# A change to a kernel

A Trainium2 kernel in raw Bass. Each change is traced through the code before it is run; then its result is given, and at the end why.

## The inputs

From the reference program:

~~~python
kernel_name = 'mk_lm_tower_d2_tok_ids256_r4_7c9a2e'
~~~

The reference program's inputs, by name, type and shape:

~~~text
x: int32 [64, 256]
L0_tok_emb_table: float32 [256, 64]
L0_tok_W1: float32 [64, 128]
L0_tok_b1: float32 [64]
L0_tok_W2: float32 [64, 64]
L0_tok_b2: float32 [64]
L0_tok_gamma: float32 [64]
L0_tok_beta: float32 [64]
L0_attn_x_mix: float32 [6, 64]
L0_attn_W_r: float32 [64, 64]
L0_attn_W_k: float32 [64, 64]
L0_attn_W_v: float32 [64, 64]
L0_attn_W_o: float32 [64, 64]
L0_attn_A_w: float32 [64, 64]
L0_attn_B_w: float32 [64, 64]
L0_attn_b_w: float32 [64]
L0_attn_A_a: float32 [64, 64]
L0_attn_B_a: float32 [64, 64]
L0_attn_b_a: float32 [64]
L0_attn_A_g: float32 [64, 128]
L0_attn_B_g: float32 [128, 64]
L0_attn_k_k: float32 [64]
L0_attn_k_a: float32 [64]
L0_attn_r_k: float32 [64]
L0_attn_gn_w: float32 [64]
L0_attn_gn_b: float32 [64]
L0_ffn_gamma: float32 [64]
L0_ffn_beta: float32 [64]
L0_ffn_Wr: float32 [64, 8]
L0_ffn_br: float32 [8]
L0_ffn_W1: float32 [8, 64, 128]
L0_ffn_b1: float32 [8, 128]
L0_ffn_W2: float32 [8, 128, 64]
L0_ffn_b2: float32 [8, 64]
L1_attn_qkv_w: float32 [64, 192]
L1_attn_qkv_b: float32 [192]
L1_attn_proj_w: float32 [64, 64]
L1_attn_proj_b: float32 [64]
L1_ffn_W_gat: float32 [64, 16]
L1_ffn_att_src: float32 [4, 4]
L1_ffn_att_dst: float32 [4, 4]
L1_ffn_b_gat: float32 [16]
L1_ffn_ln_gamma: float32 [16]
L1_ffn_ln_beta: float32 [16]
L1_ffn_W1: float32 [4, 64, 128]
L1_ffn_b1: float32 [4, 128]
L1_ffn_W2: float32 [4, 128, 64]
L1_ffn_b2: float32 [4, 64]
L1_ffn_edge_index: int32 [2, 262144]
~~~

## The kernel

This version passes the check below. Parts that the changes do not touch are left out, as marked.

~~~python
from contextlib import ExitStack
import numpy as np
import concourse.bass as bass
from concourse import mybir
ALU=mybir.AluOpType; ACT=mybir.ActivationFunctionType; AX=mybir.AxisListType
F32=mybir.dt.float32; I32=mybir.dt.int32; U32=mybir.dt.uint32; BF16=mybir.dt.bfloat16
P=128; D=64; M=16384; NT=M//P; EPS=1e-5
HALVES=[(0,slice(0,D)),(1,slice(D,P))]
GI=16
AI=32
T=256; C=64; NC=T//C; LANES=2; ITERS=64//2//LANES
DECAY=-0.6065306597126334
PE_STEPS="xg h0 proj glin vtok zz ss BKt At gtk bon G1 G2 L p2 x2 p4 x4 p8 x8 EE MKV E2 Z0 Z1 W W1T Sp0 O0 U1 Sp1 O1 U2 Sp2 O2 U3 O3 yT wo".split()
ACT_STEPS="h0s xs V th za sgt tw ta sq e1 e2 e3 lnk rn BKs Ats gts bons p2s p4s p8s EEs MKVs E2s Z0s W1Ts S1 S2 S3 Os osq lnv rstd yTs".split()
DVE_STEPS="oneh sg w cs cm a kq ssm kn A R b0 B t1 kp K rk g1 g2 l o d1 d2 d4 d8 Z1 W U1 U2 U3 mu oc var on gw gb bv ob og h".split()
COLS="b_w b_a k_k k_a r_k mr mw mk mv ma mg b_w2 b_a2 nk_a".split()
A_STEPS=dict(pe="xT qkv sc PT pv oT pj".split(), act="xs xTs q ex PTs oTs".split(), dve="kb vb mx sb sm rc on h".split())
G_STEPS=dict(pe="xT hg".split(), act="xs xTs hgs".split(), dve="ms rs md rd".split())
Y_STEPS=dict(pe=["h0","h1","y0","h2","y1","h3","y2","y3"], act=[f"g{e}" for e in range(4)], dve=["b0","b1"])
NE=262144; EC=NE//P
RC=EC
CW=64; NCH=RC//CW; NB=3; FPC=2
OOB=float(1<<20)
BIG=1e30
ROW=24
KBIAS=0x20000000
LOC=11; XL=7
class Lane:
    def __init__(self,banks,pe,act,dve,first):
        self.ps=banks; self.pe=pe; self.act=act; self.dve=dve; self.first=first
def merge_at(j,half):
    start=sum(14+i for i in range(1,j))
    return (start+1+(half*(1+j)))%2
def network():
    steps=[("x",1<<b,1<<lv if lv<LOC else 0) for lv in range(1,LOC+1) for b in range(lv-1,-1,-1)]
    for j in range(1,XL+1):
        steps+=[("sign",j,0),("move",2*j-1,0)]+[("x",16<<b,0) for b in range(j-1,-1,-1)]
        steps+=[("move",2*j,0)]+[("x",1<<b,0) for b in range(LOC-1,-1,-1)]
    return steps
def prog(nc, x, embT_d, w1T_d, tb1_d, w2T_d, rows_d, proj_d, wv_d, ag_d, lora_d, bg_d, wo_d, cols_d,
         gam_d, wr_d, br_d, w1_d, b1_d, w2_d, b2_d, qkv_d, proj1_d, wg_d, att_d, lw1_d, lb1_d, lw2_d, lb2_d, fin_d, edges, out):
    with ExitStack() as ctx:
        sb=lambda n,s,d=F32: ctx.enter_context(nc.sbuf_tensor(n,s,d))
        pt=lambda n,s,d=F32: ctx.enter_context(nc.psum_tensor(n,s,d))
        sem=lambda n: ctx.enter_context(nc.semaphore(n))
        dram=lambda n,s,d=F32: nc.dram_tensor(n,s,d,kind="Internal").ap()
        xTd=dram("xT_d",(32*D,512)); tbl=dram("node_table",(M,ROW)); yd=dram("expert_out",(M,4*D))
        keys_d=dram("sorted_keys",(NE,)); sort_d=dram("sort_exchange",(NE,)); piv_d=dram("row_pivots",(P,RC//64)); first_d=dram("row_firsts",(P,))
        ep_d=dram("end_positions",(M+1,)); gd=dram("expert_gates",(4,8,8,512)); ad_e=dram("edge_dst_terms",(NE,4)); sums_d=dram("sums_sorted",(NE,ROW))
        H=sb("h_res",[P,NT,D]); ident=sb("ident",[P,P]); ones_f=sb("ones_f",[P,P])
        A0=0; C0=12164; D0=31620; TOTAL=42300; S0=TOTAL-2*RC
        arena=sb("arena",[P,TOTAL])
        def bump(off,end):
            at=[off]
            def take(shape,dt=F32):
                n=int(np.prod(shape)); n=n if dt!=BF16 else (n+1)//2
                v=arena[:,at[0]:at[0]+n]; at[0]+=n
                assert at[0]<=end,(at[0],end)
                if dt!=F32: v=v.bitcast(dt)
                if len(shape)==2: v=v.rearrange("p (a b) -> p a b",b=shape[1])
                if len(shape)==3: v=v.rearrange("p (a b c) -> p a b c",b=shape[1],c=shape[2])
                return v
            take.at=at
            return take
        PS=[pt(f"bank{k}",[P,512]) for k in range(8)]
# ... lines 66 to 89 left out
        graw=front([2,P]); gx=front([2,P]); gsf=front([2,P])
        lora=front([2,P]); bg=front([D]); wo=front([2,D])
        cols=front([len(COLS)]); rows=front([5,D])
        onesblk=front([P])
        tab=front([2,2*D]); tm=front([2,D]); tst=front([4])
        embT=front([256])[0:D]; w1T=front([D])[0:D]; w2T=front([D])[0:D]; tb1=front([1])[0:D]; hT=front([256])[0:D]
        mg1=front([2,D]); mg2=front([2,D]); ml=front([2,D]); i64=front([D])
# ... lines 97 to 101 left out
        L=[]
        for l in range(LANES):
            B=Lane(PS[4*l:4*l+4],sem(f"pe_step_{l}"),sem(f"act_step_{l}"),sem(f"dve_step_{l}"),1); L.append(B)
            B.ld=sem(f"tokens_loaded_{l}"); B.tk=front([512],I32)
            B.oneh=front([2,512]); B.x=front([257]); B.h0=front([4,D]); B.th=front([T]); B.za=front([T])
            B.sg=front([2,T]); B.w=front([T]); B.a=front([T]); B.cs=front([T]); B.e1=front([T])
            B.e2=front([T]); B.e3=front([T]); B.kq=front([T]); B.kp=front([T])
            B.rk=front([T]); B.b0=front([T]); B.AR=front([4,2,D]); B.B=front([T]); B.K=front([T]); B.V=front([4,D])
            B.gt=front([4,D]); B.bon=front([4]); B.BK=front([2,4,D]); B.YA=front([4,2,D]); B.g1=front([4,2,D])
            B.g2=front([4,2,D]); B.lo=front([2,4,D]); B.pp=front([2,4,D]); B.p4=front([2,4,D]); B.p8=front([4,D])
            B.dta=front([4,D]); B.dtb=front([4,D]); B.EE=front([2,4,D]); B.E2=front([4,D]); B.Z0=front([4,2,D])
            B.Z1=front([4,2,D]); B.Wy=front([4,2,D]); B.W1T=front([4,D]); B.U=front([4,D]); B.S=front([4,D])
            B.O=front([4,D]); B.oc=front([4,D]); B.osq=front([4,D]); B.st=front([4,4]); B.yT=front([T])
            B.sq=B.osq.rearrange("p c d -> p (c d)"); B.rn=B.yT; B.cm=B.O.rearrange("p c d -> p (c d)")
        s_w=sem("weights_loaded"); s_c=sem("masks_ready"); s_cb=sem("masks_copied"); s_prep=sem("weights_ready");
        s_t=sem("table_matmul"); s_ta=sem("table_act"); s_tt=sem("table_ready"); s_out=sem("out_stored"); s_z=sem("zeros_ready"); s_g=sem("pool_chain")
        col=lambda n: cols[:,COLS.index(n):COLS.index(n)+1]
        STEPS=dict(pe=PE_STEPS,act=ACT_STEPS,dve=DVE_STEPS)
        def mk(eng,me):
            def wait(l,i,*names):
                for e,st,sm in (("pe",PE_STEPS,L[l].pe),("act",ACT_STEPS,L[l].act),("dve",DVE_STEPS,L[l].dve)):
                    at=[st.index(nm.split(":")[1]) for nm in names if nm.split(":")[0]==e]
                    if at: eng.wait_ge(sm,i*len(st)+max(at)+(2 if e=="dve" else 1))
                if me=="pe": nc.tensor.ldweights(zero_b[:,:],tile_position=(0,0))
            return wait
        def c4(t): return t.rearrange("p (c t) -> p c t",c=4)
        halves=HALVES
        s_mc=sem("layer_masks_ready")
# ... lines 130 to 136 left out
        xn=bump(C0,D0)([NT,D])
        sq=bump(C0+8192,D0)([NT,D])
        lst=sb("ln_stat",[P,4,NT])
        s_la=sem("norm_to_act"); s_lb=sem("norm_from_act"); s_lc=sem("norm_log")
        def lanes(pref,n,banks,first=0):
            return [Lane(PS[l*banks:(l+1)*banks],sem(f"{pref}_pe_{l}"),sem(f"{pref}_act_{l}"),sem(f"{pref}_dve_{l}"),first) for l in range(n)]
        big=bump(A0,C0); xTa=big([NT//2,P])
        take=bump(C0+8192,D0)
        GC=NT//2; lgs=take([GC,8]); t8=take([GC,8]); q0=take([GC,8]); q1=take([GC,8]); lg2=take([GC,8])
        m1=take([GC]); m2=take([GC]); i1=take([GC]); dd0=take([GC]); w12=take([2,GC]); iom=take([8])
        wfa=take([NT+4,8]); gT=take([8,512])
        FL=[]
        for l in range(2):
            B=Lane(PS[4*l:4*l+4],None,None,None,0); FL.append(B)
# ... lines 151 to 157 left out
        AL=lanes("attn1",4,2,first=1); take=bump(C0+8192,D0)
        for B in AL:
            B.xs=take([D]); B.xT=take([P]); B.Q=take([P]); B.K=take([8,D]); B.V=take([2,D]); B.E=take([8,D])
            B.PT=take([4,P]); B.mx=take([8]); B.rs=take([8]); B.o=take([D]); B.oT=take([P])
        GL=lanes("gat",2,4,first=1); take=bump(C0+8192,D0)
        for B in GL:
            B.xs=take([4,D]); B.xT=take([512]); B.tm=take([4,16])
        YL=lanes("ffn1",2,4,first=1); take=bump(D0,D0+5130)
        for B in YL:
# ... lines 167 to 170 left out
        def need(eng,B,steps,i,*names,gate=False):
            for e,sm in (("pe",B.pe),("act",B.act),("dve",B.dve)):
                at=[steps[e].index(nm.split(":")[1]) for nm in names if nm.split(":")[0]==e]
                if at: eng.wait_ge(sm,i*len(steps[e])+max(at)+1+(B.first if e=="dve" else 0))
        def ended(eng,L,steps,iters):
            for B in L:
                for e,sm in (("pe",B.pe),("act",B.act),("dve",B.dve)):
                    eng.wait_ge(sm,iters*len(steps[e])+(B.first if e=="dve" else 0))
        def four(t): return t.rearrange("p (a b) -> p a b",a=4)
        fin=sb("final_rows",[P,3,16])
        GT=32; NG=NT//GT
        fa_=bump(C0,C0+8192)
        FS=[]
        for k in range(2):
            F=Lane(None,None,None,None,0); FS.append(F)
# ... lines 186 to 196 left out
        x4=xTd.rearrange("(n p) t -> p n t",p=D); y4=yd.rearrange("(n p) (q f) -> p n q f",p=P,q=2)
        @block.sync
        def _(sp):
# ... lines 200 to 224 left out
            for l in range(LANES):
                sp.wait_ge(L[l].ld,16*(ITERS+1))
                sp.wait_ge(L[l].dve,ITERS*len(DVE_STEPS)+1); sp.wait_ge(L[l].pe,ITERS*len(PE_STEPS)); sp.wait_ge(L[l].act,ITERS*len(ACT_STEPS))
            for dst,src in [(fgam,gam_d),(fwr,wr_d),(fbr,br_d),(fw1,w1_d),(fb1,b1_d),(fw2,w2_d)]:
                sp.dma_start(dst,src).then_inc(s_fw,16)
# ... lines 230 to 246 left out
            with nc.allow_non_contiguous_dma(reason="node order"):
                sp.dma_start(ep_d[1:M+1].rearrange("(t q) -> q t",q=P),endp[:,:]).then_inc(s_ep,16)
                sp.wait_ge(s_ep,32)
                sp.dma_start(startp[:,:],ep_d[0:M].rearrange("(t q) -> q t",q=P)).then_inc(s_epl,16)
            x4=xTd.rearrange("(n p) t -> p n t",p=D)
            t4=tbl.rearrange("(n p) f -> p n f",p=P)
            sp.wait_ge(s_zf,1)
            sp.dma_start(ad_e.rearrange("(p a b) f -> p a (b f)",p=P,a=16),zfill.unsqueeze(1).broadcast_to((P,16,512))).then_inc(s_zs,16)
            with sp.Fori(0,GI) as i:
                for l in range(2):
                    need(sp,GL[l],G_STEPS,i,"act:xTs")
                    sp.dma_start(x4[:,bass.ds(i*2+l,1),:],GL[l].xT[0:D].unsqueeze(1)).then_inc(s_xst[l],16)
                    need(sp,GL[l],G_STEPS,i,"dve:rd")
                    sp.dma_start(t4[:,bass.ds((i*2+l)*4,4),:],nodeG[:,bass.ds((i*2+l)*4,4),:]).then_inc(s_tst[l],16)
            ended(sp,GL,G_STEPS,GI)
            for l in range(2): sp.wait_ge(s_xst[l],16*GI); sp.wait_ge(s_tst[l],16*GI)
            def y_load(i):
                for l in range(2):
                    if i: need(sp,YL[l],Y_STEPS,i-1,"pe:h3")
                    sp.dma_start(YL[l].xT[0:D].unsqueeze(1),x4[:,i*2+l:i*2+l+1,:]).then_inc(s_xld[l],16)
            def y_store(i):
                for q in range(2):
                    for l in range(2):
                        need(sp,YL[l],Y_STEPS,i,f"dve:b{q}")
                        sp.dma_start(y4[:,(i*2+l)*4:(i*2+l)*4+4,q,:],four(YL[l].ys[:,q,:])).then_inc(s_yst[q][l],16)
# ... lines 272 to 283 left out
            def y_in(i,first):
                for b in range(2):
                    if not first: sp.wait_ge(s_yu,2*i+b-1)
                    sp.dma_start(yb[b],yv[:,bass.ds((i*2+b)*8,8),:]).then_inc(s_yl[b],16)
# ... lines 288 to 294 left out
        def _(pool):
            G=nc.gpsimd; n=[0]
            def lk(ins):
                n[0]+=1; ins.then_inc(s_g,1); pool.wait_ge(s_g,n[0])
# ... lines 299 to 308 left out
            lk(G.memset(raw[:,:,:],0.0))
            lk(G.memset(graw[:,:,:],0.0)); lk(G.memset(wo[:,:,:],0.0)); G.memset(lora[:,:,:],0.0).then_inc(s_z,1)
            pool.wait_ge(s_z,1)
            lk(G.iota(ip_i[:,:],pattern=[[P,2]],base=0,channel_multiplier=1))
# ... lines 313 to 315 left out
            lk(G.memset(flag.rearrange("p (c t) -> p c t",c=NC)[:,:,0:1],0.0))
            aff=lambda o,pat,mult,base,op: G.affine_select(out=o,in_=ones_f[0:o.shape[0],0:64] if len(o.shape)==2 and o.shape[1]==64 else ones_f[:,:],compare_op=op,fill=0.0,base=base,pattern=pat,channel_multiplier=mult)
            lk(aff(ident[:,:],[[1,P]],-1,0,ALU.is_equal))
            lk(aff(mrep[:,0,:],[[1,D]],-1,0,ALU.is_gt))
# ... lines 320 to 323 left out
            pool.wait_ge(s_c,1)
            for l in range(LANES): pool.wait_ge(L[l].ld,16*(ITERS+1))
            for l in range(LANES): pool.wait_ge(L[l].dve,ITERS*len(DVE_STEPS)+1); pool.wait_ge(L[l].pe,ITERS*len(PE_STEPS)); pool.wait_ge(L[l].act,ITERS*len(ACT_STEPS))
            G.memset(zfill,0.0).then_inc(s_zf,1)
            pool.wait_ge(s_i2,1)
# ... lines 329 to 345 left out
                for c in range(CW):
                    G.indirect_dma_start(out=rch[:,j%NB,c,:],out_offset=None,in_=tbl,
                        in_offset=bass.IndirectOffsetOnAxis(ap=gidx[:,j*CW+c:j*CW+c+1],axis=0)).then_inc(s_gat[j%NB],16)
            for k in range(NB): pool.wait_ge(s_sst[k],16*len(range(k,NCH,NB)))
            G.indirect_dma_start(out=fixr,out_offset=None,in_=sums_d,in_offset=bass.IndirectOffsetOnAxis(ap=fidx[:,0:1],axis=0)).then_inc(s_fg,16)
            pool.wait_ge(s_fw2,1)
            G.indirect_dma_start(out=sums_d,out_offset=bass.IndirectOffsetOnAxis(ap=fidx[:,0:1],axis=0),in_=fixr,in_offset=None).then_inc(s_fs,16)
            pool.wait_ge(s_fs,16)
            for t in range(NT):
                G.indirect_dma_start(out=ends[:,t,:],out_offset=None,in_=sums_d,in_offset=bass.IndirectOffsetOnAxis(ap=eidx[:,t:t+1],axis=0)).then_inc(s_eg[t//GT],16)
        @block.tensor
        def _(pe):
            mm=lambda o,a,b,st=True,sp_=True: nc.tensor.matmul(o,a,b,start=st,stop=sp_,skip_group_check=True)
            ps0=L[0].ps
            pe.wait_ge(s_w,16*16)
            mm(ps0[0][0:D,0:256],w1T[:,:],embT[:,:]).then_inc(s_t,1)
            pe.wait_ge(s_ta,1)
            for v in range(2):
                r=mm(ps0[1][:,v*D:(v+1)*D],hT[:,v*P:(v+1)*P],w2T[:,:])
            r.then_inc(s_t,1)
            pe.wait_ge(s_tt,1)
            pe.wait_ge(s_c,1)
            wait=mk(pe,"pe")
            def it(i):
                def step(fn):
                    for l in range(LANES):
                        B=L[l]
                        r=fn(l,B,lambda *n: wait(l,i,*n))
                        r.then_inc(B.pe,1)
                def xg(l,B,w):
                    w("dve:oneh")
                    for h,s in halves:
                        for v in range(2):
                            r=mm(B.ps[0][s,0:T],tab[:,v,0:D],B.oneh[:,v,h*T:(h+1)*T],v==0,v==1)
                    return r
                step(xg)
                def h0(l,B,w):
                    for t in range(4):
                        for v in range(2):
                            r=mm(B.ps[1][:,t*D:(t+1)*D],B.oneh[:,v,t*P:(t+1)*P],tab[:,v,D:2*D],v==0,v==1)
                    return r
                step(h0)
                def proj(l,B,w):
                    w("act:xs")
                    for q in range(4):
                        o=B.ps[q//2][:,(q%2)*T:(q%2+1)*T]
                        mm(o,wx[:,q,:],B.x[:,1:257],True,False); r=mm(o,ws[:,q,:],B.x[:,0:256],False,True)
                    return r
                step(proj)
                def glin(l,B,w):
                    for h,s in halves:
                        o=B.ps[2][:,h*T:(h+1)*T]
                        mm(o,gx[:,h,:],B.x[:,1:257],True,False); r=mm(o,gsf[:,h,:],B.x[:,0:256],False,True)
                    return r
                step(glin)
                def vtok(l,B,w):
                    for c in range(4):
                        for h,s in halves:
                            o=B.ps[3][s,c*D:(c+1)*D]
                            mm(o,B.x[s,1+c*D:1+c*D+D],vx[s,:],True,False); r=mm(o,B.x[s,c*D:c*D+D],vs[s,:],False,True)
                    return r
                step(vtok)
                def zz(l,B,w):
                    w("act:th","act:za")
                    mm(B.ps[1][:,0:T],lora[:,0,:],B.th[:,:]); return mm(B.ps[1][:,T:2*T],lora[:,1,:],B.za[:,:])
                step(zz)
                def ss(l,B,w):
                    w("act:sq","act:sgt")
                    return mm(B.ps[2][:,0:T],onesblk[:,:],B.sq[:,:])
                step(ss)
                def each(o,a,b,l,B):
                    for c in range(4):
                        for h,s in halves:
                            r=mm(o(c)[s],a(c)[s],b(c)[s])
                    return r
                def BKt(l,B,w):
                    w("act:tw","act:ta","dve:B","dve:K")
                    each(lambda c:B.ps[1][:,c*D:(c+1)*D],lambda c:B.B[:,c*D:(c+1)*D],lambda c:idh,l,B)
                    return each(lambda c:B.ps[1][:,T+c*D:T+(c+1)*D],lambda c:B.K[:,c*D:(c+1)*D],lambda c:idh,l,B)
                step(BKt)
                def At(l,B,w):
                    w("act:V","dve:A")
                    return each(lambda c:B.ps[3][:,c*D:(c+1)*D],lambda c:B.AR[:,c,0,:],lambda c:idh,l,B)
                step(At)
                def gtk(l,B,w):
                    w("dve:sg","dve:ssm")
                    for c in range(4):
                        for h,s in halves:
                            r=mm(B.ps[2][s,T+c*D:T+(c+1)*D],B.sg[:,h,c*D:(c+1)*D],bg[:,:])
                    return r
                step(gtk)
                def bon(l,B,w):
                    w("dve:rk","act:Ats")
                    for c in range(4):
                        for h,s in halves:
                            r=mm(B.ps[3][s,T+c:T+c+1],B.rk[s,c*D:(c+1)*D],col("r_k")[s])
                    return r
                step(bon)
                def G1(l,B,w):
                    w("dve:kq","dve:R","dve:rk")
                    return each(lambda c:B.ps[0][:,c*P:(c+1)*P],lambda c:B.B[:,c*D:(c+1)*D],lambda c:B.AR[:,c,:,:].rearrange("p a b -> p (a b)"),l,B)
                step(G1)
                def G2(l,B,w):
                    w("dve:ssm","act:gts")
                    return each(lambda c:B.ps[2][:,c*P:(c+1)*P],lambda c:B.K[:,c*D:(c+1)*D],lambda c:B.AR[:,c,:,:].rearrange("p a b -> p (a b)"),l,B)
                step(G2)
                def Lm(l,B,w):
                    w("act:BKs")
                    return each(lambda c:B.ps[1][:,c*D:(c+1)*D],lambda c:B.AR[:,c,0,:],lambda c:B.B[:,c*D:(c+1)*D],l,B)
                step(Lm)
                def p2(l,B,w):
                    w("dve:g1","dve:l","act:Ats","act:bons")
                    each(lambda c:B.ps[3][:,c*D:(c+1)*D],lambda c:B.g1[:,c,0,:],lambda c:B.lo[:,0,c,:],l,B)
                    return each(lambda c:B.ps[3][:,T+c*D:T+(c+1)*D],lambda c:B.lo[:,0,c,:],lambda c:B.g1[:,c,0,:],l,B)
                step(p2)
                def x2(l,B,w):
                    w("act:p2s","dve:d1")
                    return each(lambda c:B.ps[0][:,c*D:(c+1)*D],lambda c:B.pp[:,0,c,:],lambda c:B.dta[:,c,:],l,B)
                step(x2)
                def p4(l,B,w):
                    w("dve:g2")
                    each(lambda c:B.ps[2][:,c*D:(c+1)*D],lambda c:B.pp[:,1,c,:],lambda c:B.pp[:,0,c,:],l,B)
                    return each(lambda c:B.ps[2][:,T+c*D:T+(c+1)*D],lambda c:B.pp[:,0,c,:],lambda c:B.pp[:,1,c,:],l,B)
                step(p4)
                def x4(l,B,w):
                    w("act:p4s","dve:d2")
                    return each(lambda c:B.ps[0][:,T+c*D:T+(c+1)*D],lambda c:B.p4[:,0,c,:],lambda c:B.dtb[:,c,:],l,B)
                step(x4)
                def p8(l,B,w):
                    w("dve:o")
                    return each(lambda c:B.ps[1][:,c*D:(c+1)*D],lambda c:B.p4[:,1,c,:],lambda c:B.p4[:,0,c,:],l,B)
                step(p8)
                def x8(l,B,w):
                    w("act:p8s","dve:d4")
                    return each(lambda c:B.ps[1][:,T+c*D:T+(c+1)*D],lambda c:B.p8[:,c,:],lambda c:B.dta[:,c,:],l,B)
                step(x8)
                def EE(l,B,w):
                    w("dve:d8","act:p2s")
                    each(lambda c:B.ps[3][:,c*D:(c+1)*D],lambda c:B.dtb[:,c,:],lambda c:B.lo[:,1,c,:],l,B)
                    return each(lambda c:B.ps[3][:,T+c*D:T+(c+1)*D],lambda c:B.lo[:,1,c,:],lambda c:B.dtb[:,c,:],l,B)
                step(EE)
                def MKV(l,B,w):
                    return each(lambda c:B.ps[0][:,c*D:(c+1)*D],lambda c:B.g2[:,c,0,:],lambda c:B.V[:,c,:],l,B)
                step(MKV)
                def E2(l,B,w):
                    w("act:EEs","act:MKVs")
                    return each(lambda c:B.ps[0][:,T+c*D:T+(c+1)*D],lambda c:B.EE[:,0,c,:],lambda c:B.EE[:,1,c,:],l,B)
                step(E2)
                f2=lambda t: (lambda c: t[:,c,:,:].rearrange("p a b -> p (a b)"))
                def Z0(l,B,w):
                    w("act:MKVs")
                    return each(lambda c:B.ps[2][:,c*P:(c+1)*P],lambda c:B.dtb[:,c,:],f2(B.YA),l,B)
                step(Z0)
                def Z1(l,B,w):
                    w("act:Z0s","act:E2s")
                    return each(lambda c:B.ps[1][:,c*P:(c+1)*P],lambda c:B.E2[:,c,:],f2(B.Z0),l,B)
                step(Z1)
                def Wf(l,B,w):
                    w("dve:Z1")
                    return each(lambda c:B.ps[3][:,c*P:(c+1)*P],lambda c:B.EE[:,1,c,:],f2(B.Z1),l,B)
                step(Wf)
                def W1T(l,B,w):
                    w("dve:W")
                    return each(lambda c:B.ps[0][:,c*D:(c+1)*D],lambda c:B.Wy[:,c,1,:],lambda c:idh,l,B)
                step(W1T)
                uu=lambda B,c: (B.Wy[:,0,0,:] if c==0 else B.U[:,c,:])
                for c in range(4):
                    if c:
                        def U(l,B,w):
                            w("act:W1Ts",f"act:S{c}")
                            for h,s in halves: r=mm(B.ps[2][s,c*D:(c+1)*D],B.W1T[s,c,:],B.S[s,c,:])
                            return r
                        step(U)
                    if c<3:
                        def Sp(l,B,w):
                            if c: w(f"dve:U{c}")
                            for h,s in halves:
                                o=B.ps[1][s,c*D:(c+1)*D]
                                mm(o,B.BK[s,0,c,:],uu(B,c)[s],True,False)
                                r=mm(o,B.BK[s,1,c,:],B.V[s,c,:],False,c==0)
                                if c: r=mm(o,idh[s],B.S[s,c,:],False,True)
                            return r
                        step(Sp)
                    def Oc(l,B,w):
                        if c==3: w("dve:U3")
                        for h,s in halves:
                            o=B.ps[3][s,c*D:(c+1)*D]
                            mm(o,B.g1[s,c,1,:],uu(B,c)[s],True,False)
                            r=mm(o,B.g2[s,c,1,:],B.V[s,c,:],False,c==0)
                            if c: r=mm(o,B.AR[s,c,1,:],B.S[s,c,:],False,True)
                        return r
                    step(Oc)
                def yT(l,B,w):
                    w("dve:og")
                    return each(lambda c:B.ps[2][:,T+c*D:T+(c+1)*D],lambda c:B.oc[:,c,:],lambda c:idh,l,B)
                step(yT)
                def wof(l,B,w):
                    w("act:yTs")
                    for t in range(2):
                        r=mm(B.ps[0][:,T+t*P:T+(t+1)*P],B.yT[:,t*P:(t+1)*P],wo[:,:,:].rearrange("p h d -> p (h d)"))
                    return r
                step(wof)
            idh=i64
            with pe.Fori(0,ITERS) as i:
                it(i)
            for l in range(LANES): pe.wait_ge(L[l].dve,ITERS*len(DVE_STEPS)+1)
            pe.wait_ge(s_mc,1); pe.wait_ge(s_fw,16*10)
            def turned(g):
                pe.wait_ge(s_xn,g//8+1)
                if g>=2: pe.wait_ge(s_xs,g-1)
                for u in range(4): r=nc.tensor.transpose(PS[g%2][:,u*P:(u+1)*P],xn[:,8*g+2*u:8*g+2*u+2,:].rearrange("p a d -> p (a d)"),ident[:,:])
                r.then_inc(s_xt,1)
            def logits(g):
                pe.wait_ge(s_xs,g+1)
                for u in range(4):
                    for l,s in HALVES: r=mm(PS[(2,6)[g//8]+l][:,(4*(g%8)+u)*8:(4*(g%8)+u+1)*8],xTa[s,4*g+u,:],fwr[s,:])
                r.then_inc(s_lg,1)
            turned(0)
            for g in range(1,NK+1):
                if g<NK: turned(g)
                logits(g-1)
            for b in range(8):
                pe.wait_ge(s_gw,b//4+1)
                if b>=4: pe.wait_ge(s_ws,b-3)
                for k in range(4):
                    for u in range(4):
                        t=8*(2*b+k//2)+2*u+k%2
                        r=mm(PS[(4,5,0,1)[b%4]][32*k:32*k+32,u*P:(u+1)*P],wfa[:,t:t+4,:].rearrange("p a b -> p (a b)"),ident[:,:])
                r.then_inc(s_wt,1)
            pe.wait_ge(s_ws,8); pe.wait_ge(s_xs,NK)
            LAST=8*NK
            def hidden(l,n):
                B=FL[l]; s=HALVES[l][1]
                if n>=2: pe.wait_ge(B.ge,n-1)
                mm(B.ps[n%2][:,:],fw1[s,n%8,:],xTa[s,4*(n//8):4*(n//8)+4,:].rearrange("p u t -> p (u t)")).then_inc(B.h,1)
            def expert(l,n):
                B=FL[l]; e=n%8; k=n//8; q=e//2; m=5*k+(0,1,3,4)[q]
                if e%2==0:
                    if q<2 and k: pe.wait_ge(B.mu,4*k-1+q)
                    if q==2: pe.wait_ge(B.mu,4*k+2)
                    if q==3: pe.wait_ge(B.ha,k) if k else pe.wait_ge(B.mu,1)
                pe.wait_ge(B.ge,n+1)
                mm(B.ps[2+m%2][HALVES[(e%2)^l][1],:],fw2[:,e,:],B.hT[:,n%2,:]).then_inc(B.y,1)
            def back(l,k):
                B=FL[l]; m=5*(k+1)+2
                pe.wait_ge(B.ad,3*k+3); pe.wait_ge(B.mu,4*k+5 if k+1<NK else 4*NK)
                for u in range(4): r=mm(B.ps[2+m%2][:,u*D:(u+1)*D],B.acc[:,k%2,u*P:(u+1)*P],i2)
                r.then_inc(B.bk,1)
# ... lines 594 to 604 left out
            with pe.Fori(0,AI) as i:
                def step(fn,*names):
                    for B in AL:
                        need(pe,B,A_STEPS,i,*names)
                        fn(B).then_inc(B.pe,1)
                def xT(B):
                    pe.wait_ge(B.dve,i*len(A_STEPS["dve"])+1)
                    return mm(B.ps[0][0:D,0:P],B.xs,ident[:,:])
                step(xT,"act:xs")
                def qkv(B):
                    for h,s in HALVES:
                        w=slice(h*D,(h+1)*D)
                        mm(B.ps[0][s,P:P+D],aw[0:D+1,0:D],B.xT[0:D+1,w])
                        mm(B.ps[0][s,P+D:2*P],aw[0:D+1,D:2*D],B.xT[0:D+1,w])
                        for _,s2 in HALVES: r=mm(B.ps[0][s2,2*P+h*D:2*P+(h+1)*D],B.xT[0:D+1,w],aw[0:D+1,2*D:3*D])
                    return r
                step(qkv,"act:xTs")
                step(lambda B: mm(B.ps[1][:,:],B.Q,B.K.rearrange("p h j -> p (h j)")),"act:q","dve:kb")
                def PT(B):
                    for g in range(4): r=mm(B.ps[1][:,g*P:(g+1)*P],B.E[:,2*g:2*g+2,:].rearrange("p a b -> p (a b)"),ident[:,:])
                    return r
                step(PT,"act:ex","dve:sb")
                def pv(B):
                    for h,s in HALVES:
                        for g in range(4):
                            r=mm(B.ps[0][s,384+g*16:384+(g+1)*16],B.PT[:,g,h*D:(h+1)*D],B.V[:,h,g*16:(g+1)*16])
                    return r
# ... lines 632 to 635 left out
            with pe.Fori(0,GI) as i:
                def step(fn,*names):
                    for B in GL:
                        need(pe,B,G_STEPS,i,*names)
                        fn(B).then_inc(B.pe,1)
                def xT(B):
                    for t in range(4): r=mm(B.ps[0][0:D,t*P:(t+1)*P],B.xs[:,t,:],ident[:,:])
                    return r
                step(xT,"act:xs")
                def hg(B):
                    for t in range(4): r=mm(B.ps[1][:,t*16:(t+1)*16],B.xT[0:D,t*P:(t+1)*P],gw[0:D])
                    return r
                step(hg,"act:xTs")
            ended(pe,GL,G_STEPS,GI)
            with pe.Fori(0,GI) as i:
                def h(e,B): return mm(B.ps[e%2][:,:],lw1[0:D,e,:],B.xT[0:D])
                def y(e,B):
                    for t in range(4): r=mm(four(B.ps[2+e//2][:,:])[:,t,(e%2)*D:(e%2+1)*D],B.hT[:,e%2,t*P:(t+1)*P],lw2[:,e,:])
                    return r
                for k,e in [("h",0),("h",1),("y",0),("h",2),("y",1),("h",3),("y",2),("y",3)]:
                    for l,B in enumerate(YL):
                        if k=="h":
                            if e==0: pe.wait_ge(s_xld[l],16*i+16)
                            h(e,B).then_inc(B.pe,1)
                        else:
                            need(pe,B,Y_STEPS,i,f"act:g{e}")
                            if e==0: pe.wait_ge(B.dve,i*len(Y_STEPS["dve"])+1)
                            y(e,B).then_inc(B.pe,1)
            pe.wait_ge(s_ct,1)
            for k in range(3): r=nc.tensor.transpose(PS[0][0:20,k*P:(k+1)*P],rowx[:,k,:],ident[:,:])
            r.then_inc(s_cp,1)
            pe.wait_ge(s_ct,2)
            nc.tensor.transpose(PS[1][:,0:20],cS[0:20,0:P],ident[0:20,0:20])
            nc.tensor.transpose(PS[1][:,32:52],cM[0:20,0:P],ident[0:20,0:20]).then_inc(s_cp,1)
        @block.scalar
        def _(act):
            A=nc.scalar
            act.wait_ge(s_t,1)
            A.activation(hT[:,:],L[0].ps[0][0:D,0:256],ACT.Relu,bias=tb1[:,0:1]).then_inc(s_ta,1)
            for k in range(2):
                act.wait_ge(s_tv,k+1)
                A.activation(tst[:,0:2],tst[:,2:4],ACT.Ln).then_inc(s_ta,1)
                act.wait_ge(s_ta,2+2*k)
                A.activation(tst[:,0:2],tst[:,0:2],ACT.Exp,scale=-0.5).then_inc(s_ta,1)
            act.wait_ge(s_tt,1)
            wait=mk(act,"act")
            xr=x.rearrange("(j b) t -> j (b t)",b=2)
            for l in range(LANES): act.dma_start(L[l].tk[:,:],xr[l:l+1,:].broadcast_to((P,512))).then_inc(L[l].ld,16)
            def it(i):
                def step(fn,*need):
                    for l in range(LANES):
                        wait(l,i,*need)
                        fn(L[l]).then_inc(L[l].act,1)
                step(lambda B:A.copy(B.h0[:,:,:],B.ps[1][:,0:T].rearrange("p (c t) -> p c t",c=4)),"pe:h0")
                for l in range(LANES):
                    wait(l,i,"dve:oneh")
                    act.dma_start(L[l].tk[:,:],xr[bass.ds((i+1)*LANES+l,1),:].broadcast_to((P,512))).then_inc(L[l].ld,16)
                step(lambda B:A.copy(B.x[:,1:257],B.ps[0][:,0:T]),"pe:xg")
                step(lambda B:A.copy(B.V[:,:,:],c4(B.ps[3][:,0:T])),"pe:vtok")
                step(lambda B:A.activation(B.th[:,:],B.ps[1][:,0:T],ACT.Tanh),"pe:proj")
                step(lambda B:A.copy(B.za[:,:],B.ps[1][:,T:2*T]),"pe:proj")
                step(lambda B:A.activation(B.sg[:,:,:],B.ps[2][:,:].rearrange("p (h t) -> p h t",h=2),ACT.Tanh,scale=0.5),"pe:glin")
                step(lambda B:A.activation(B.w[:,:],B.ps[1][:,0:T],ACT.Tanh,scale=0.5,bias=col("b_w2")),"pe:zz")
                step(lambda B:A.activation(B.a[:,:],B.ps[1][:,T:2*T],ACT.Tanh,scale=0.5,bias=col("b_a2")),"pe:zz")
                step(lambda B:A.activation(B.sq[:,:],B.ps[0][:,T:2*T],ACT.Square,scale=col("k_k")),"pe:proj")
                step(lambda B:A.activation(B.e1[:,:],B.cs[:,:],ACT.Exp),"dve:cs")
                step(lambda B:A.activation(B.e2[:,:],B.cm[:,:],ACT.Exp),"dve:cm")
                step(lambda B:A.activation(B.e3[:,:],B.cs[:,:],ACT.Exp,scale=-1.0),"dve:cs")
                step(lambda B:A.activation(B.rn[:,:],B.b0[:,:],ACT.Ln,scale=float(2**30)),"dve:ssm")
                step(lambda B:A.activation(B.rn[:,:],B.rn[:,:],ACT.Exp,scale=-0.5,bias=lnb[:,0:1]),"act:lnk")
                step(lambda B:A.copy(B.BK[:,:,:,:],B.ps[1][:,:].rearrange("p (k c t) -> p k c t",k=2,c=4)),"pe:BKt")
                step(lambda B:A.copy(B.YA[:,:,1,:],c4(B.ps[3][:,0:T])),"pe:At")
                step(lambda B:A.copy(B.gt[:,:,:],c4(B.ps[2][:,T:2*T])),"pe:gtk")
                step(lambda B:A.copy(B.bon[:,:],B.ps[3][:,T:T+4]),"pe:bon")
                step(lambda B:A.copy(B.pp[:,:,:,:],B.ps[3][:,:].rearrange("p (k c t) -> p k c t",k=2,c=4)),"pe:p2")
                step(lambda B:A.copy(B.p4[:,:,:,:],B.ps[2][:,:].rearrange("p (k c t) -> p k c t",k=2,c=4)),"pe:p4")
                step(lambda B:A.copy(B.p8[:,:,:],c4(B.ps[1][:,0:T])),"pe:p8")
                step(lambda B:A.copy(B.EE[:,:,:,:],B.ps[3][:,:].rearrange("p (k c t) -> p k c t",k=2,c=4)),"pe:EE")
                step(lambda B:A.copy(B.YA[:,:,0,:],c4(B.ps[0][:,0:T])),"pe:MKV")
                step(lambda B:A.copy(B.E2[:,:,:],c4(B.ps[0][:,T:2*T])),"pe:E2")
                step(lambda B:A.copy(B.Z0[:,:,:,:],B.ps[2][:,:].rearrange("p (c a t) -> p c a t",a=2,c=4)),"pe:Z0")
                step(lambda B:A.copy(B.W1T[:,:,:],c4(B.ps[0][:,0:T])),"pe:W1T")
                for c in range(3):
                    step(lambda B:A.activation(B.S[:,c+1,:],B.ps[1][:,c*D:(c+1)*D],ACT.Copy,scale=B.e1[:,(c+1)*D-1:(c+1)*D]),f"pe:Sp{c}")
                step(lambda B:A.copy(B.O[:,:,:],c4(B.ps[3][:,0:T])),"pe:O3")
                step(lambda B:A.activation(B.osq[:,:,:],B.oc[:,:,:],ACT.Square),"dve:oc")
                step(lambda B:A.activation(B.st[:,:,2],B.st[:,:,1],ACT.Ln,scale=1.0/D,bias=lnb[:,1:2]),"dve:var")
                step(lambda B:A.activation(B.st[:,:,3],B.st[:,:,2],ACT.Exp,scale=-0.5),"act:lnv")
                step(lambda B:A.copy(B.yT[:,:],B.ps[2][:,T:2*T]),"pe:yT")
            with act.Fori(0,ITERS) as i:
                it(i)
            for l in range(LANES): act.wait_ge(L[l].dve,ITERS*len(DVE_STEPS)+1)
            for l in range(LANES): act.wait_ge(L[l].ld,16*(ITERS+1))
            nl=[0]
            def norm_act(k):
                for c in range(2):
                    h=slice(c*D,(c+1)*D)
                    nl[0]+=1; act.wait_ge(s_la,nl[0])
                    A.activation(sq[:,h,:],xn[:,h,:],ACT.Square).then_inc(s_lb,1)
                    nl[0]+=1; act.wait_ge(s_la,nl[0])
                    A.activation(lst[:,2,h],lst[:,1,h],ACT.Ln,scale=1.0/D,bias=eps[:,0:1]).then_inc(s_lc,1)
                    act.wait_ge(s_lc,nl[0]//2)
                    A.activation(lst[:,3,h],lst[:,2,h],ACT.Exp,scale=-0.5).then_inc(s_lb,1)
            norm_act(0); norm_act(1)
            act.wait_ge(s_fw,16*10)
            for g in range(NK):
                act.wait_ge(s_xt,g+1)
                A.activation(xTa[:,4*g:4*g+4,:].rearrange("p u t -> p (u t)"),PS[g%2][:,:],ACT.Identity,scale=fgam[:,0:1],bias=fgam[:,1:2]).then_inc(s_xs,1)
            for c in range(2):
                act.wait_ge(s_gd,c+1)
                A.activation(dd0,dd0,ACT.Tanh,scale=0.5).then_inc(s_gt,1)
                for b in range(4*c,4*c+4):
                    act.wait_ge(s_wt,b+1)
                    A.copy(gT[:,b,:],PS[(4,5,0,1)[b%4]][:,:]).then_inc(s_ws,1)
            for n in range(8*NK):
                for B in FL:
                    act.wait_ge(B.h,n+1)
                    if n>=2: act.wait_ge(B.y,n-1)
                    A.activation(B.hT[:,n%2,:],B.ps[n%2][:,:],ACT.Gelu,bias=fb1[:,n%8:n%8+1]).then_inc(B.ge,1)
            for B in FL: act.wait_ge(B.ha,NK)
            norm_act(2)
            s_=slice
            with act.Fori(0,AI) as i:
                def step(fn,*names):
                    for l,B in enumerate(AL):
                        need(act,B,A_STEPS,i,*names)
                        fn(B,l).then_inc(B.act,1)
                def xs(B,l):
                    return A.copy(B.xs.unsqueeze(1),xn[:,bass.ds(i*4+l,1),:])
                step(xs)
                step(lambda B,l:A.copy(B.xT[0:D],B.ps[0][0:D,0:P]),"pe:xT")
                def q(B,l):
                    A.copy(B.Q[0:D,0:D],B.ps[0][0:D,P:P+D]); return A.copy(B.Q[D:P,D:P],B.ps[0][D:P,P:P+D])
                step(q,"pe:qkv")
                step(lambda B,l:A.activation(B.E,B.E,ACT.Exp,scale=8**-0.5),"dve:sb")
                step(lambda B,l:A.copy(B.PT.rearrange("p a b -> p (a b)"),B.ps[1][:,:]),"pe:PT")
                step(lambda B,l:A.copy(B.oT[0:D],B.ps[0][0:D,0:P]),"pe:oT")
            ended(act,AL,A_STEPS,AI)
            norm_act(3)
            def gat(i,first):
                def step(fn,*names):
                    for l,B in enumerate(GL):
                        need(act,B,G_STEPS,i,*names)
                        fn(B,l).then_inc(B.act,1)
                step(lambda B,l:A.copy(B.xs,xn[:,bass.ds((i*2+l)*4,4),:]))
                def xTs(B,l):
                    if not first: act.wait_ge(s_xst[l],16*i)
                    return A.copy(B.xT[0:D],B.ps[0][0:D,:])
                step(xTs,"pe:xT")
                def hgs(B,l):
                    return A.copy(nodeG[:,bass.ds((i*2+l)*4,4),0:16],B.ps[1][:,0:D].rearrange("p (t f) -> p t f",t=4))
                step(hgs,"pe:hg")
            gat(0,True)
# ... lines 789 to 799 left out
            for k in range(2):
                act.wait_ge(s_ca,k+1)
                v=(cT[0:20,3:5,:] if k==0 else fixw)
                A.activation(v,v,ACT.Exp).then_inc(s_ce,1)
            for g in range(NG):
                F=FS[g%2]
# ... lines 806 to 814 left out
        def _(dve):
            V=nc.vector; n=[0]
            def lk(ins):
                n[0]+=1; ins.then_inc(s_v,1); dve.wait_ge(s_v,n[0])
# ... lines 819 to 830 left out
            dve.wait_ge(s_key,1)
            for l in range(LANES):
                V.memset(L[l].x[:,0:1],0.0)
            V.memset(lnb[:,0:1],float(15*np.log(2.0))); V.memset(lnb[:,1:2],D*1e-5)
# ... lines 835 to 840 left out
            for s in (slice(0,D),slice(D,P)):
# ... lines 842 to 845 left out
                lk(V.tensor_tensor(ml[s,0,:],mrep[:,2,:],mrep[:,3,:],ALU.mult))
                V.tensor_tensor(ml[s,1,:],mrep[:,2,:],ml[s,0,:],ALU.subtract) if s.start==0 else V.tensor_copy(ml[s,1,:],ml[0:D,1,:])
                lk(V.tensor_copy(tst[:,0:1],ip[:,0:1]))
            for q,m in enumerate(["mr","mk","mw","ma"]):
# ... lines 850 to 861 left out
            def norm(dst,k):
                lk(V.tensor_reduce(tst[:,2:4],h0,AX.X,ALU.add))
                lk(V.tensor_scalar(tst[:,2:4],tst[:,2:4],1.0/D,None,ALU.mult))
                lk(V.tensor_tensor(dst,h0,tst[:,2:4].unsqueeze(2).broadcast_to((P,2,D)),ALU.subtract))
                lk(V.tensor_tensor(tm[:,:,:],dst,dst,ALU.mult))
                lk(V.tensor_reduce(tst[:,2:4],tm[:,:,:],AX.X,ALU.add))
                V.tensor_scalar(tst[:,2:4],tst[:,2:4],1.0/D,EPS,ALU.mult,ALU.add).then_inc(s_tv,1)
                dve.wait_ge(s_ta,3+2*k)
                lk(V.tensor_tensor(dst,dst,tst[:,0:2].unsqueeze(2).broadcast_to((P,2,D)),ALU.mult))
# ... lines 871 to 880 left out
            NET=network(); at=[0]; hold=[0.0]; src=[0]; PASS=8
            thf=thr[:,:].bitcast(F32)
            def exchange(d,up):
                x,y=K[src[0]],K[1-src[0]]
                if not up:
                    x,y=(t.rearrange("p (b w d) -> p b w d",w=2,d=d) for t in (x,y))
                    V.tensor_tensor(y[:,:,0,:],x[:,:,0,:],x[:,:,1,:],ALU.min)
                    lk(V.tensor_tensor(y[:,:,1,:],x[:,:,0,:],x[:,:,1,:],ALU.max))
                else:
                    x,y=(t.rearrange("p (g u b w d) -> p g u b w d",u=2,b=up//(2*d),w=2,d=d) for t in (x,y))
                    for u in range(2):
                        V.tensor_tensor(y[:,:,u,:,0,:],x[:,:,u,:,0,:],x[:,:,u,:,1,:],ALU.max if u else ALU.min)
                        last=V.tensor_tensor(y[:,:,u,:,1,:],x[:,:,u,:,0,:],x[:,:,u,:,1,:],ALU.min if u else ALU.max)
                    lk(last)
            def below(t0,n,w,keys,c,out):
                lk(V.tensor_tensor(c,keys,thf[:,t0:t0+n].unsqueeze(2).broadcast_to((P,n,w)),ALU.is_lt))
                lk(V.tensor_reduce(out[:,t0:t0+n],c,AX.X,ALU.add))
# ... lines 898 to 921 left out
            SORT=len(NET)+PASS+2
            clock=[0.0]
            def burst(i,t,most):
                now=i*ITER_US+t
                while most and at[0]<SORT and now>=hold[0]:
                    kind=NET[at[0]][0] if at[0]<len(NET) else "move" if at[0]==len(NET) else "x"
                    sort_step(); most-=1; now+=2.5
                    if kind=="move": hold[0]=now+ROUND_US
            ITER_US=104.0; ROUND_US=26.0
            dve.wait_ge(s_key,1)
            def it(i):
                def step(fn,*need):
                    for l in range(LANES):
                        wait(l,i,*need)
                        fn(L[l],l).then_inc(L[l].dve,1)
                def oneh(B,l):
                    dve.wait_ge(B.ld,16*i+16)
                    V.tensor_scalar(B.oneh[:,0,:],B.tk[:,:],ip[:,0:1],None,ALU.is_equal)
                    return V.tensor_scalar(B.oneh[:,1,:],B.tk[:,:],ip[:,1:2],None,ALU.is_equal)
# ... lines 941 to 971 left out
                def oc(B,l):
                    return V.scalar_tensor_tensor(out=B.oc[:,:,:],in0=s4(B.st[:,:,0]),scalar=-1.0/D,in1=B.O[:,:,:],op0=ALU.mult,op1=ALU.add)
                step(oc,"dve:mu")
                def var(B,l):
                    return V.tensor_reduce(B.st[:,:,1],B.osq[:,:,:],AX.X,ALU.add)
# ... lines 977 to 986 left out
            for l in range(LANES):
                dve.wait_ge(L[l].ld,16*(ITERS+1))
                dve.wait_ge(L[l].pe,ITERS*len(PE_STEPS)); dve.wait_ge(L[l].act,ITERS*len(ACT_STEPS)); dve.wait_ge(L[l].dve,ITERS*len(DVE_STEPS)+1)
            lk(V.memset(eps[:,:],EPS))
            dve.wait_ge(s_mc,1)
            lk(V.tensor_copy(iot[:,:],iot_i[:,:]))
            nl=[0]; nb=[0]
            def norm(src,dst,each=None):
                for c in range(2):
                    h=slice(c*D,(c+1)*D); row=lambda k: lst[:,k,h].unsqueeze(2).broadcast_to((P,D,D))
                    lk(V.tensor_reduce(lst[:,0,h],src[:,h,:],AX.X,ALU.add))
                    V.scalar_tensor_tensor(out=dst[:,h,:],in0=row(0),scalar=-1.0/D,in1=src[:,h,:],op0=ALU.mult,op1=ALU.add).then_inc(s_la,1)
                    nl[0]+=1; nb[0]+=1; dve.wait_ge(s_la,nl[0]); dve.wait_ge(s_lb,nb[0])
                    V.tensor_reduce(lst[:,1,h],sq[:,h,:],AX.X,ALU.add).then_inc(s_la,1)
                    nl[0]+=1; nb[0]+=1; dve.wait_ge(s_lb,nb[0])
                    last=V.tensor_tensor(dst[:,h,:],dst[:,h,:],row(3),ALU.mult)
                    if each is None: lk(last)
                    else: last.then_inc(each,1); dve.wait_ge(each,c+1)
            norm(H[:,:,:],xn)
            b4=lambda t: t.unsqueeze(1).broadcast_to((P,4)+tuple(t.shape[1:]))
# ... lines 1007 to 1031 left out
            def result(l,k):
                B=FL[l]; m=5*(k+1)+2; v=H[:,8*k:8*k+8,:].rearrange("p (u a) d -> p u a d",a=2)[:,:,l,:]
                dve.wait_ge(B.bk,k+1)
                V.tensor_tensor(v,v,B.ps[2+m%2][:,0:256].rearrange("p (u d) -> p u d",u=4),ALU.add).then_inc(B.ha,1)
            for k in range(NK):
                for q in range(4):
# ... lines 1038 to 1040 left out
                    for l,B in enumerate(FL):
# ... lines 1042 to 1046 left out
                        if q==3: dve.wait_ge(B.ad,3*k+1)
                        V.scalar_tensor_tensor(out=B.tm[:,q%2,:] if q else B.acc[:,k%2,:],in0=B.ps[2+m%2][:,:],scalar=fb2[l][:,q:q+1],in1=B.G[:,k%2,q,:],op0=ALU.add,op1=ALU.mult).then_inc(B.mu,1)
                    if q:
                        for l,B in enumerate(FL):
# ... lines 1051 to 1116 left out
                def step(fn,*names):
                    for l,B in enumerate(AL):
                        need(dve,B,A_STEPS,i,*names)
                        fn(B,l).then_inc(B.dve,1)
                step(lambda B,l:V.tensor_tensor(B.K,B.ps[0][:,P+D:2*P].unsqueeze(1).broadcast_to((P,8,D)),h8(hmask),ALU.mult),"act:q")
                def vb(B,l):
                    v=lambda t: t.rearrange("p (g e d) -> p g e d",g=8,e=2)
                    return V.tensor_tensor(v(B.V.rearrange("p w f -> p (w f)")),v(B.ps[0][:,2*P:3*P]),vmask.unsqueeze(1).unsqueeze(3).broadcast_to((P,8,2,8)),ALU.mult)
# ... lines 1125 to 1130 left out
                def hh(B,l):
                    v=H[:,bass.ds(i*4+l,1),:]
                    return V.tensor_tensor(v,v,B.ps[0][:,448:512].unsqueeze(1),ALU.add)
# ... lines 1134 to 1138 left out
                def step(fn,*names):
                    for l,B in enumerate(GL):
                        need(dve,B,G_STEPS,i,*names)
                        if not names[1:]: dve.wait_ge(B.dve,i*len(G_STEPS["dve"])+1)
                        fn(B,l).then_inc(B.dve,1)
# ... lines 1144 to 1152 left out
            def bias1(i):
                for q in range(2):
                    for l,B in enumerate(YL):
                        if i: dve.wait_ge(s_yst[q][l],16*i)
                        need(dve,B,Y_STEPS,i,f"pe:y{2*q+1}")
                        v=lambda t: t.rearrange("p (t f) -> p t f",t=4)
                        V.tensor_tensor(v(B.ys[:,q,:]),v(B.ps[2+q][:,:]),b4(lb2[:,2*q:2*q+2,:].rearrange("p a b -> p (a b)")),ALU.add).then_inc(B.dve,1)
# ... lines 1160 to 1220 left out
            for g in range(NG):
                F=FS[g%2]; ts=slice(g*GT,(g+1)*GT)
                E=ends[:,ts,:]; G4=nodeG[:,ts,:]
# ... lines 1224 to 1277 left out
_NAMES="x embT w1T tb1 w2T rows proj wv ag lora bg wo cols gam wr br w1 b1 w2 b2 qkv proj1 wg att lw1 lb1 lw2 lb2 fin edges".split()
def kernel(**q):
# ... lines 1280 to 1292 left out
        proj=_np.stack([g['W_r'],g['W_k'],g['A_w'],g['A_a']],1),wv=two(g['W_v']),ag=g['A_g'],
# ... lines 1294 to 1301 left out
    for name in _NAMES:
        v = _np.ascontiguousarray(ins[name])
        arrays[f"in_{name}_dram"] = v
        args.append(nc.dram_tensor(f"in_{name}_dram", v.shape, _mybir.dt.from_np(v.dtype), kind="ExternalInput").ap())
    args.append(nc.dram_tensor("out_dram", (16384, 64), _mybir.dt.float32, kind="ExternalOutput").ap())
# ... lines 1307 to 1310 left out
~~~

## The check

Each version is built for the chip and then run in the instruction-level simulator with its race detector on. The run must end, and the outputs must be finite and agree with the reference within bounds. A version can fail by a data race, a semaphore race, a deadlock, NaN or inf, wrong values, a read of memory that it has not written, or a refusal by the build. The simulator fills memory that was never written with NaN and refuses most reads of bytes that still belong to an earlier tile.

## Change 1, to the kernel above

~~~diff
--- before.py
+++ after.py
@@ -10,8 +10,8 @@
 AI=32
 T=256; C=64; NC=T//C; LANES=2; ITERS=64//2//LANES
 DECAY=-0.6065306597126334
-PE_STEPS="xg h0 proj glin vtok zz ss BKt At gtk bon G1 G2 L p2 x2 p4 x4 p8 x8 EE MKV E2 Z0 Z1 W W1T Sp0 O0 U1 Sp1 O1 U2 Sp2 O2 U3 O3 yT wo".split()
-ACT_STEPS="h0s xs V th za sgt tw ta sq e1 e2 e3 lnk rn BKs Ats gts bons p2s p4s p8s EEs MKVs E2s Z0s W1Ts S1 S2 S3 Os osq lnv rstd yTs".split()
+PE_STEPS="xg proj glin vtok zz ss BKt At gtk bon G1 G2 L p2 x2 p4 x4 p8 x8 EE MKV E2 Z0 Z1 W W1T Sp0 O0 U1 Sp1 O1 U2 Sp2 O2 h0 U3 O3 yT wo".split()
+ACT_STEPS="xs V th za sgt tw ta sq e1 e2 e3 lnk rn BKs Ats gts bons p2s p4s p8s EEs MKVs E2s Z0s W1Ts S1 S2 h0s S3 Os osq lnv rstd yTs".split()
 DVE_STEPS="oneh sg w cs cm a kq ssm kn A R b0 B t1 kp K rk g1 g2 l o d1 d2 d4 d8 Z1 W U1 U2 U3 mu oc var on gw gb bv ob og h".split()
 COLS="b_w b_a k_k k_a r_k mr mw mk mv ma mg b_w2 b_a2 nk_a".split()
 A_STEPS=dict(pe="xT qkv sc PT pv oT pj".split(), act="xs xTs q ex PTs oTs".split(), dve="kb vb mx sb sm rc on h".split())
@@ -379,12 +379,6 @@
                             r=mm(B.ps[0][s,0:T],tab[:,v,0:D],B.oneh[:,v,h*T:(h+1)*T],v==0,v==1)
                     return r
                 step(xg)
-                def h0(l,B,w):
-                    for t in range(4):
-                        for v in range(2):
-                            r=mm(B.ps[1][:,t*D:(t+1)*D],B.oneh[:,v,t*P:(t+1)*P],tab[:,v,D:2*D],v==0,v==1)
-                    return r
-                step(h0)
                 def proj(l,B,w):
                     w("act:xs")
                     for q in range(4):
@@ -535,6 +529,14 @@
                             if c: r=mm(o,B.AR[s,c,1,:],B.S[s,c,:],False,True)
                         return r
                     step(Oc)
+                    if c<3:
+                        def h0(l,B,w):
+                            for t in ((0,),(1,),(2,3))[c]:
+                                for v in range(2): r=mm(B.ps[1][:,T+t*D:T+(t+1)*D],B.oneh[:,v,t*P:(t+1)*P],tab[:,v,D:2*D],v==0,v==1)
+                            return r
+                        if c<2:
+                            for l in range(LANES): h0(l,L[l],None)
+                        else: step(h0)
                 def yT(l,B,w):
                     w("dve:og")
                     return each(lambda c:B.ps[2][:,T+c*D:T+(c+1)*D],lambda c:B.oc[:,c,:],lambda c:idh,l,B)
@@ -686,7 +688,6 @@
                     for l in range(LANES):
                         wait(l,i,*need)
                         fn(L[l]).then_inc(L[l].act,1)
-                step(lambda B:A.copy(B.h0[:,:,:],B.ps[1][:,0:T].rearrange("p (c t) -> p c t",c=4)),"pe:h0")
                 for l in range(LANES):
                     wait(l,i,"dve:oneh")
                     act.dma_start(L[l].tk[:,:],xr[bass.ds((i+1)*LANES+l,1),:].broadcast_to((P,512))).then_inc(L[l].ld,16)
@@ -716,6 +717,7 @@
                 step(lambda B:A.copy(B.Z0[:,:,:,:],B.ps[2][:,:].rearrange("p (c a t) -> p c a t",a=2,c=4)),"pe:Z0")
                 step(lambda B:A.copy(B.W1T[:,:,:],c4(B.ps[0][:,0:T])),"pe:W1T")
                 for c in range(3):
+                    if c==2: step(lambda B:A.copy(B.h0[:,:,:],c4(B.ps[1][:,T:2*T])),"pe:h0")
                     step(lambda B:A.activation(B.S[:,c+1,:],B.ps[1][:,c*D:(c+1)*D],ACT.Copy,scale=B.e1[:,(c+1)*D-1:(c+1)*D]),f"pe:Sp{c}")
                 step(lambda B:A.copy(B.O[:,:,:],c4(B.ps[3][:,0:T])),"pe:O3")
                 step(lambda B:A.activation(B.osq[:,:,:],B.oc[:,:,:],ACT.Square),"dve:oc")
~~~

### Trace

1. The diff, hunk by hunk.
   - PE_STEPS moves `h0` from second place to between `O2` and `U3`. ACT_STEPS moves `h0s` from first place to between `S2` and `S3`.
   - The PE function `h0`, which wrote bank 1 columns 0:256, is removed after `xg`.
   - In the PE loop over c, after `Oc`, a new `h0` writes `B.ps[1][:,T+t*D:...]`. It does t=0 at c=0, t=1 at c=1 and t=2,3 at c=2. Only the c=2 call goes through `step`.
   - The ACT copy `h0s` at the top is removed.
   - The new ACT copy `h0s` reads `ps[1][:,T:2*T]` before S3 and waits `pe:h0`.

2. Counts. PE_STEPS still has 39 names: Sp0=26, O0=27, U1=28, Sp1=29, O1=30, U2=31, Sp2=32, O2=33, h0=34, U3=35. Emission at c=2 is U2, Sp2, O2, h0, then U3 and O3, which agrees. The c=0 and c=1 parts add no increment, so the counter still moves by 39 per trip. ACT_STEPS still has 34 names: S1=25, S2=26, h0s=27, S3=28, and the emission agrees. At i=0 `h0s` waits pe≥35, at i=15 pe≥15*39+35=620, and PE reaches each.

3. Is there a cycle? PE h0 at c=2 has no wait. ACT h0s needs it, S3 follows h0s, and U3 waits `act:S3`. PE has issued h0 before U3, so the chain runs forward.

4. Removed block and its waits. `proj` waits `act:xs` and overwrites bank 1, which formerly relied on h0s preceding xs. Now bank 1's last reader in the previous trip is S3. PE's U3 waited on S3 before that trip ended, so proj is covered. On ACT, `V`, `th` and the rest do not use `B.h0`. The DMA into `tk` keeps its `dve:oneh` wait.

5. Lifetime of `B.oneh`. It is now read until late in trip i. DVE rewrites it at trip i+1, after its own last steps of trip i. DVE's `og` precedes PE `yT`, and `wo` follows. The wait in DVE step `h` is on a left-out line. Its operand is the output of wo, and PE starts and completes matmuls in program order, so a wait on wo would cover h0. `oneh` is its own `front` allocation. `tab` is a printed constant of the loop.

6. `B.h0` as destination. ACT h0s of trip i follows PE xg of trip i, which waited for oneh of trip i, hence after DVE's step h of trip i-1. The reader in trip i comes late. PE wo waits `act:yTs`, which is later on ACT than h0s, so a reader behind wo sees the data.

7. PSUM contents. Do other writes destroy columns T:2T of bank 1 between the c=0 part and h0s? Sp1 writes columns 64:128 and Sp2 128:192, both below 256. Before the first part, Z1 filled all of bank 1. Wf waited `dve:Z1`, so that read is over. Each h0 column group is a closed pair, start at v==0 and stop at v==1. Its start clears only has_written bits of the bank, not data, and no Sp group is open then because each Sp closes its own groups. The values stay right.

8. Who else touches bank 1 while the h0 parts run? At c=0 PE issues Sp0 (lane 0, lane 1), O0 (both), then `h0(l,L[l],None)`. The argument w is None and the body never calls it, so there is no wait. ACT meanwhile runs `A.activation(B.S[:,c+1,:],B.ps[1][:,c*D:(c+1)*D],ACT.Copy,...)` with only `pe:Sp0`, which is pe≥27 at i=0. It reads bank 1 columns 0:64 on all 128 partitions. PE writes bank 1 columns 256:320 on all 128 partitions.

9. Does any line order the two? S1 waits for Sp0, which lies before the h0 part. The first PE wait on S1 is `f"act:S{c}"` in U1, which comes after the h0 part. O0 waits on nothing at c=0. So S1 and the t=0 matmuls are free to overlap, for both lanes (banks 1 and 5).

10. Are disjoint columns enough? The Trainium skill's PSUM page says a TensorE write and a ScalarE read in one bank and one 32-partition quadrant collide whatever the columns, and the hardware does not arbitrate. The kernel's waits follow that rule: `bon` writes bank 3 from column T and waits `act:Ats`, whose read is columns 0:T; `gtk` waits `dve:ssm` in the same way in bank 2. The new parts have no such wait.

11. Middle part, c=1. U1 waited S1, then Sp1 and O1, then h0 t=1 writes bank 1 columns 320:384. S2 reads bank 1 columns 64:128 once pe reaches 30, and `act:S2` is first waited in U2. It is the same overlap. Last part, c=2: h0s waits pe≥35 and S3 stands behind it on ACT's in-order queue, so S3 starts after h0 completed. S2 was waited by U2. This part is ordered. All 16 trips repeat the pattern.

12. Operands and space. The matmul shapes are 128x128 by 128x64 into one bank in fp32, and the ACT copy from PSUM to SBUF is legal. No tile grows.

13. Weighing. Counts, deadlock, data lifetime and values close. What stays open is PE writing bank 1 while ACT's S1 (and S2) reads it, unordered on every trip from the first. The forecast is a PSUM bank conflict, reported as a data race. The remaining doubt is whether the detector flags disjoint columns of one bank.

Verdict before the run: it fails with a data race (chance of passing: 12 in 100).

### Result

The version failed with a data race.

~~~text
PsumBankConflict: PSUM bank conflict (core 0): Activation READ(bank1) and the earlier PE WRITE(bank1) both use PSUM bank 1, partitions 0-31, and nothing orders them: the earlier instruction is PE instruction #520 and engine Activation is only synchronized with PE instructions through #507.
Prior Instruction I-9132 :  PE Matmult out=[dt.float32@bank1_set+256:[[512, 128], [1, 64]]] in=[dt.float32@arena_set+3470:[[42300, 128], [1, 64]], dt.float32@arena_set+6171:[[42300, 128], [1, 128]]] start_tensor_calc=True stop_tensor_calc=False tile_size=(128, 128) tile_position=(0, 0) 
Current Instruction I-11514 : ACT Activation wait:S[pe_step_0]>=R[Activation_tmp_11511] out=[dt.float32@arena_set+20064:[[42300, 128], [1, 64]]] in=[dt.float32@bank1_set:[[512, 128], [1, 64]], 0, dt.float32@arena_set+9563:[[42300, 128], [1, 1]], 0] func=ActivationFunctionType.Copy  update:S[act_step_0]++1
~~~

## Trying a fix

Steps 8 to 11 found this fault. The write at `bank1_set+256` (PE #520) is lane 0's t=0 part at v==0. I-11514, reading `bank1_set`, is S1, synchronized only through #507. Each part must precede its `Sp`, behind the wait for the previous read; c=1 needs that too.

~~~diff
--- before.py
+++ after.py
@@ -512,4 +512,10 @@
                         step(U)
                     if c<3:
+                        def h0(l,B,w):
+                            for t in ((0,),(1,),(2,3))[c]:
+                                for v in range(2): r=mm(B.ps[1][:,T+t*D:T+(t+1)*D],B.oneh[:,v,t*P:(t+1)*P],tab[:,v,D:2*D],v==0,v==1)
+                            return r
+                        if c<2:
+                            for l in range(LANES): h0(l,L[l],None)
                         def Sp(l,B,w):
                             if c: w(f"dve:U{c}")
@@ -530,12 +536,5 @@
                         return r
                     step(Oc)
-                    if c<3:
-                        def h0(l,B,w):
-                            for t in ((0,),(1,),(2,3))[c]:
-                                for v in range(2): r=mm(B.ps[1][:,T+t*D:T+(t+1)*D],B.oneh[:,v,t*P:(t+1)*P],tab[:,v,D:2*D],v==0,v==1)
-                            return r
-                        if c<2:
-                            for l in range(LANES): h0(l,L[l],None)
-                        else: step(h0)
+                    if c==2: step(h0)
                 def yT(l,B,w):
                     w("dve:og")
~~~

The t=0 part now precedes Sp0, after PE waited for `dve:Z1` and `dve:W`; t=1 follows U1's wait for S1 and precedes Sp1, which S2 awaits. The last part still follows U2's wait for S2, and S3 follows `h0s`. Counts and step order stay. The remaining risk is a left-out DVE line: the U1 step likely reads bank 2, but a bank 1 read there would meet t=1. A pass is likely. Chance of passing: 88 in 100.

The patched version passed the check.

The run confirms that the reported conflict is gone; the patched version was not run on a chip. The patch cures the fault. It gives up the places behind `O0` and `O1` for t=0 and t=1. "Each part must precede its `Sp`" is too wide: t=2,3 still follow Sp2, and t=0 could also stand after U1. The t=1 move was not tested alone. The forecast's U1 reading guesses at left-out lines.

## Why change 1 failed

In the passing kernel `h0` used bank 1 right after `xg`. `h0s` preceded `xs` on ACT, and `proj` waited `act:xs`, so that read was over before PE wrote the bank again.

The rule is on the PSUM page: two engines on one bank and quadrant at the same time collide even at disjoint columns. By that page a chip raises error 1004 and can return wrong read data when the accesses overlap in time (not run).

The trace in hindsight. The forecast was right. Steps 8 and 9 decided it, and step 11 found the second place. The recounts hold: 39 and 34 names, thresholds 35 and 620, and at i=0 S1 waits for 27 and S2 for 30. Steps 5 and 6 rested on left-out DVE lines, and so did step 10's `gtk` example, whose `ssm` body is not printed. The doubt in step 13 is settled: the checker does flag disjoint columns of one bank. The second overlap in step 11, S2 against the t=1 part, was unordered too by the printed lines, but was not reported. The patched version has neither overlap, though `h0` still writes bank 1: t=0 precedes `Sp0`, and t=1 stands between U1, which waits for S1, and `Sp1`, for which S2 waits.

To carry over. When PE work is moved into spare columns of a PSUM bank, list every ScalarE or VectorE access around the new place to that bank in a 32-partition quadrant that the new writes touch, and find the wait, with queue order where it helps, that puts each one before or after the new writes, whatever the columns.
